# A change to a kernel

A Trainium2 kernel in Tile for eight cores. Each change is traced through the code before it is run; then its result is given, and at the end why.

## The inputs

From the reference program:

~~~python
kernel_name = 'mk_seq_preln_d1_jaxref_r8_9bf31f'
~~~

The reference program's inputs, by name, type and shape, before any split over the cores:

~~~text
L0_attn_hidden_states: bfloat16 [8, 512, 128]
L0_attn_Wq: bfloat16 [128, 512]
L0_attn_Wk: bfloat16 [128, 512]
L0_attn_Wv: bfloat16 [128, 512]
L0_attn_Wbeta: bfloat16 [128, 64]
L0_attn_Wtg: bfloat16 [128, 64]
L0_attn_mode_logits: bfloat16 [8, 8]
L0_attn_log_decay: bfloat16 [8, 8]
L0_attn_omega_log_scale: bfloat16 [8, 8]
L0_attn_Wg: bfloat16 [128, 512]
L0_attn_Wo: bfloat16 [512, 128]
L0_ffn_gate_w: bfloat16 [8, 128]
L0_ffn_w13_weight: bfloat16 [8, 512, 128]
L0_ffn_w2_weight: bfloat16 [8, 128, 256]
~~~

## The kernel

This version passes the check below.

~~~python
import math
from concourse import mybir
import concourse.bass as bass
from concourse.kernels.custom_comms.mesh import tile_mesh_allgather_device, tile_mesh_alltoall_device
F32 = mybir.dt.float32
BF = mybir.dt.bfloat16
I32 = mybir.dt.int32
ALU = mybir.AluOpType
AF = mybir.ActivationFunctionType
AX = mybir.AxisListType
R8 = ("core_a", "core_b", "hbm")
GROUPS = [list(range(8))]
def input_shard_spec():
    return {
        "L0_attn_Wq": (None, R8),
        "L0_attn_Wk": (None, R8),
        "L0_attn_Wv": (None, R8),
        "L0_attn_Wg": (None, R8),
        "L0_attn_Wbeta": (None, R8),
        "L0_attn_Wtg": (None, R8),
        "L0_attn_mode_logits": (R8, None),
        "L0_attn_log_decay": (R8, None),
        "L0_attn_omega_log_scale": (R8, None),
    }
def kernel(tc, ins, outs):
    nc = tc.nc
    class Engine:
        def __init__(self, eng):
            self.eng, self.pin = eng, False
        def __getattr__(self, name):
            call = getattr(self.eng, name)
            def made(*args, **kw):
                ins = call(*args, **kw)
                if self.pin:
                    tc.keep_in_program_order(ins)
                return ins
            return made
    V, A, P, T = Engine(nc.vector), Engine(nc.scalar), Engine(nc.gpsimd), Engine(nc.tensor)
    PE = T
    x_in = ins["L0_attn_hidden_states"]
    out = outs[0]
    from contextlib import ExitStack
    with tc.psum_pool(name="ps", bufs=2) as psp, ExitStack() as stack, ExitStack() as phase:
        BATCH = ((0, 2), (2, 1), (3, 1))
        CST = ("XB0", "XB1", "vsel", "zer", "eps5", "idf", "idb", "mine0", "mine1", "mine2")
        WRK = ("kg", "qg", "Kd", "gC", "PT", "XT", "S0", "S1", "Sg0", "Sg1", "r", "u", "Vn", "gT", "NA", "X", "xtmp", "M")
        pools = {n: stack.enter_context(tc.sbuf_pool(name=n, bufs=b)) for n, b in (("cst", 1), ("wrk", 2))}
        for n, b in (("rcst", 1), ("rwrk", 2)):
            pools[n] = phase.enter_context(tc.sbuf_pool(name=n, bufs=b))
        _nm = [0]
        def ct(shape, dt, name):
            return pools["cst" if name in CST else "rcst"].tile(shape, dt, name=name)
        def wt(shape, dt, tag, bufs=2):
            _nm[0] += 1
            return pools["wrk" if tag in WRK else "rwrk"].tile(shape, dt, name="%s_%d" % (tag, _nm[0]), tag=tag, bufs=bufs)
        PSB = {"a": 2, "b": 1, "c": 2, "d": 2, "e": 1}
        def pt(tag, dt=F32, cols=512):
            _nm[0] += 1
            return psp.tile([128, cols], dt, name="ps%s_%d" % (tag, _nm[0]), tag="ps" + tag, bufs=PSB[tag])
        def mm(o, l, r, start=True, stop=True):
            return PE.matmul(o, l, r, start=start, stop=stop, skip_group_check=True)
        xt = {}
        def load_x(c4):
            t = wt([128, 8, 128], BF, "xt", 1)
            nc.sync.dma_start(out=t[:], in_=x_in[:, c4 * 128:(c4 + 1) * 128, :].rearrange("b t d -> t b d"))
            xt[c4] = t
        Wq = ct([128, 2, 64], BF, "Wq")
        Wk = ct([128, 2, 64], BF, "Wk")
        Wv = ct([128, 64], BF, "Wv")
        Wg = ct([128, 64], BF, "Wg")
        Wgt = ct([128, 16], BF, "Wgt")
        par = ct([128, 24], BF, "par")
        for j, n in enumerate(("mode_logits", "log_decay", "omega_log_scale")):
            nc.scalar.dma_start(out=par[:, j * 8:j * 8 + 8], in_=ins["L0_attn_" + n][0:1, :].to_broadcast([128, 8]))
        load_x(0)
        for w, n in ((Wq, "Wq"), (Wk, "Wk")):
            nc.sync.dma_start(out=w[:, 0, :], in_=ins["L0_attn_" + n][:, :])
            nc.sync.dma_start(out=w[:, 1, :], in_=ins["L0_attn_" + n][:, :])
        nc.sync.dma_start(out=Wv[:], in_=ins["L0_attn_Wv"][:, :])
        nc.sync.dma_start(out=Wg[:], in_=ins["L0_attn_Wg"][:, :])
        nc.scalar.dma_start(out=Wgt[:, 0:8], in_=ins["L0_attn_Wtg"][:, :])
        nc.scalar.dma_start(out=Wgt[:, 8:16], in_=ins["L0_attn_Wbeta"][:, :])
        load_x(1)
        eps6 = ct([128, 1], F32, "eps6")
        P.memset(eps6[:], 1e-6)
        eps5 = ct([128, 1], F32, "eps5")
        P.memset(eps5[:], 1e-5)
        pidx = ct([128, 1], I32, "pidx")
        for q in range(4):
            P.iota(pidx[32 * q:32 * q + 32], pattern=[[0, 1]], base=0, channel_multiplier=1)
        tpi = wt([128, 512], I32, "kg", 8)
        P.iota(tpi[:], pattern=[[1, 512]], base=0, channel_multiplier=0)
        idf = ct([128, 128], F32, "idf")
        P.memset(idf[:], 1.0)
        P.affine_select(out=idf[:], in_=idf[:], pattern=[[-1, 128]], compare_op=ALU.is_equal, fill=0.0, base=0, channel_multiplier=1)
        idb = ct([128, 128], BF, "idb")
        P.tensor_copy(idb[:], idf[:])
        tri = ct([128, 128], F32, "tri")
        P.memset(tri[:], 1.0)
        P.affine_select(out=tri[:], in_=tri[:], pattern=[[1, 128]], compare_op=ALU.is_ge, fill=0.0, base=0, channel_multiplier=-1)
        t4 = tri[:].rearrange("p (a b) -> p a b", a=4)
        P.affine_select(out=t4, in_=t4, pattern=[[-32, 4], [0, 32]], compare_op=ALU.is_ge, fill=0.0, base=0, channel_multiplier=1)
        P.affine_select(out=t4, in_=t4, pattern=[[32, 4], [0, 32]], compare_op=ALU.is_ge, fill=0.0, base=31, channel_multiplier=-1)
        ntri = ct([128, 128], F32, "ntri")
        P.tensor_scalar(ntri[:], tri[:], -1.0, None, op0=ALU.mult)
        perm = ct([128, 2, 2, 32], BF, "perm")
        id4 = idb[:].rearrange("p (a h b) -> p a h b", a=2, h=2)
        P.tensor_copy(perm[:, :, 0, :], id4[:, :, 1, :])
        P.tensor_scalar(perm[:, :, 1, :], id4[:, :, 0, :], -1.0, None, op0=ALU.mult)
        half = ct([128, 128], BF, "half")
        P.memset(half[:], 0.5)
        zer = ct([128, 128], BF, "zer")
        P.memset(zer[:], 0.0)
        selE = []
        for mp2 in range(2):
            s = ct([128, 128], BF, "selE%d" % mp2)[64:72]
            P.memset(s, 1.0)
            s2 = s.rearrange("p (a b) -> p a b", a=2)
            P.affine_select(out=s2, in_=s2, pattern=[[-2, 2], [0, 64]], compare_op=ALU.is_ge, fill=0.0, base=-4 * mp2, channel_multiplier=1)
            P.affine_select(out=s2, in_=s2, pattern=[[2, 2], [0, 64]], compare_op=ALU.is_ge, fill=0.0, base=1 + 4 * mp2, channel_multiplier=-1)
            selE.append(s)
        base = ct([128, 32], BF, "base")
        P.memset(base[:], 0.0)
        bm = base[96:128]
        P.affine_select(out=bm, in_=bm, pattern=[[1, 32]], compare_op=ALU.is_ge, fill=-30000.0, base=0, channel_multiplier=-1)
        RH = [ct([128, 16, 4, 32], BF, "RH%d" % i) for i in range(2)]
        for t in RH:
            for h in range(2):
                d = t[32 * h:32 * h + 32].rearrange("p q c t -> p q (c t)")
                V.tensor_copy(d, idb[32 * h:32 * h + 32, 32 * h:32 * h + 16].unsqueeze(2).to_broadcast([32, 16, 128]))
            V.tensor_copy(t[96:128].rearrange("p q c t -> p (q c) t"), base[96:128, :].unsqueeze(1).to_broadcast([32, 64, 32]))
        LA = ct([128, 16, 128], BF, "LA")
        P.memset(LA[0:64], 0.0)
        sg = ct([128, 128], BF, "sg")
        P.memset(sg[:], 0.0)
        g8 = sg[64:72]
        P.memset(g8, 1.0)
        s4 = g8.rearrange("p (a b) -> p a b", a=4)
        P.affine_select(out=s4, in_=s4, pattern=[[-2, 4], [0, 32]], compare_op=ALU.is_ge, fill=0.0, base=0, channel_multiplier=1)
        P.affine_select(out=s4, in_=s4, pattern=[[2, 4], [0, 32]], compare_op=ALU.is_ge, fill=0.0, base=1, channel_multiplier=-1)
        P.tensor_copy(sg[96:128].rearrange("p (a b) -> p a b", a=4), idb[96:128, 96:128].unsqueeze(1).to_broadcast([32, 4, 32]))
        V.tensor_copy(LA[64:128], sg[64:128].unsqueeze(1).to_broadcast([64, 16, 128]))
        for t in RH:
            V.memset(t[64:96], 0.0)
        RG = {}
        NB = 2
        kqI = []
        for i in range(NB):
            t = ct([128, 33, 64], BF, "kqI%d" % i)
            kqI.append(t)
        def fill_ident():
            for t in kqI:
                for h in range(2):
                    V.tensor_copy(t[64 * h:64 * h + 64, 32, :], idb[64 * h:64 * h + 64, 64 * h:64 * h + 64])
        A.preload_act_table_set("natural_log_exp_and_others")
        def ln_rows(src, dst, nt, order=None):
            st = wt([128, nt, 6], F32, "bst")
            mv = wt([128, nt, 2], F32, "bmv")
            for i in range(nt):
                V.bn_stats(st[:, i, :], src[:, i, :])
            for i in range(nt):
                V.bn_aggr(mv[:, i, :], st[:, i, :])
            with order or ExitStack():
                A.activation(mv[:, :, 1], mv[:, :, 1], AF.Ln, bias=eps5[:])
                A.activation(mv[:, :, 1], mv[:, :, 1], AF.Exp, scale=-0.5)
            for i in range(nt):
                V.tensor_scalar(dst[:, i, :], src[:, i, :], mv[:, i, 0:1], mv[:, i, 1:2], op0=ALU.subtract, op1=ALU.mult)
        def norm_x(c4, late=False):
            xn = wt([128, 8, 128], BF, "xn", 1)
            ln_rows(xt[c4], xn, 8, tc.issue_after(relog.ins) if late and c4 < 2 else None)
            return xn
        normed = {0: norm_x(0)}
        parf = ct([128, 24], F32, "parf")
        V.tensor_copy(parf[:], par[:])
        mx = ct([128, 1], F32, "mx")
        V.tensor_reduce(mx[:], parf[:, 0:8], axis=AX.X, op=ALU.max)
        we = ct([128, 8], F32, "we")
        V.tensor_scalar(we[:], parf[:, 0:8], mx[:], None, op0=ALU.subtract)
        A.activation(we[:], we[:], AF.Exp)
        wsum = ct([128, 1], F32, "wsum")
        V.tensor_reduce(wsum[:], we[:], axis=AX.X, op=ALU.add)
        V.reciprocal(wsum[:], wsum[:])
        V.tensor_scalar(we[:], we[:], wsum[:], 0.125, op0=ALU.mult, op1=ALU.mult)
        vsel = ct([128, 2, 4, 4, 32], BF, "vsel")
        for m in range(8):
            V.tensor_scalar(vsel[:, m // 4, :, m % 4, :], idb[:].rearrange("p (c t) -> p c t", c=4), we[:, m:m + 1], -1.0, op0=ALU.mult, op1=ALU.mult)
        lrho = ct([128, 8], F32, "lrho")
        lt = ct([128, 8], F32, "lt")
        A.activation(lt[:], parf[:, 8:16], AF.Abs)
        A.activation(lt[:], lt[:], AF.Exp, scale=-1.0)
        A.activation(lt[:], lt[:], AF.Ln, bias=1.0)
        V.tensor_scalar(lrho[:], parf[:, 8:16], -1.0, 0.0, op0=ALU.mult, op1=ALU.min)
        V.tensor_tensor(out=lrho[:], in0=lrho[:], in1=lt[:], op=ALU.subtract)
        pf = ct([128, 1], F32, "pf")
        V.tensor_copy(pf[:], pidx[:])
        V.tensor_scalar(pf[:], pf[:], -math.log(10000.0) / 32.0, None, op0=ALU.mult)
        freq = ct([128, 2, 2], F32, "freq")
        for h in range(2):
            sl = slice(64 * h, 64 * h + 64)
            V.tensor_copy(freq[sl], parf[sl, 16:24].rearrange("p (mq mp m2) -> p m2 mp mq", mq=2, mp=2)[:, h])
        A.activation(freq[:], freq[:], AF.Exp, bias=pf[:])
        V.tensor_scalar(freq[:], freq[:], 1.0 / (2.0 * math.pi), None, op0=ALU.mult)
        fr = freq[:].rearrange("p a b -> p (a b)")
        tpf = wt([128, 512], F32, "qg", 9)
        V.tensor_copy(tpf[:], tpi[:])
        cosk = ct([128, 4, 512], BF, "cosk")
        sink = ct([128, 4, 512], BF, "sink")
        MAGIC = 12582912.0
        M4 = [128, 4, 128]
        hs_ = []
        for c4 in range(4):
            ts = slice(c4 * 128, c4 * 128 + 128)
            u = wt(M4, F32, "kg", 8)
            E = V if c4 < 2 else P
            E.tensor_tensor(out=u[:], in0=tpf[:, ts].unsqueeze(1).to_broadcast(M4), in1=fr.unsqueeze(2).to_broadcast(M4), op=ALU.mult)
            n = wt(M4, F32, "qg", 9)
            E.tensor_scalar(n[:], u[:], MAGIC, MAGIC, op0=ALU.add, op1=ALU.subtract)
            E.tensor_tensor(out=u[:], in0=u[:], in1=n[:], op=ALU.subtract)
            h_ = wt(M4, F32, "Kd", 8)
            i1 = A.activation(h_[:], u[:], AF.Sin, scale=math.pi)
            if c4 == 0:
                tc.keep_in_program_order(i1)
            A.activation(sink[:, :, ts], u[:], AF.Sin, scale=2.0 * math.pi)
            hs_.append(h_)
        def trig_cos(c4):
            ts = slice(c4 * 128, c4 * 128 + 128)
            h_ = hs_[c4]
            V.tensor_tensor(out=h_[:], in0=h_[:], in1=h_[:], op=ALU.mult)
            V.tensor_scalar(cosk[:, :, ts], h_[:], -2.0, 1.0, op0=ALU.mult, op1=ALU.add)
        def trig_rest(i):
            trig_cos(i + 1)
        relog = A.preload_act_table_set("natural_log_exp_and_others")
        tc.keep_in_program_order(relog)
        trig_cos(0)
        Vn, gT = {}, {}
        mine = [ct([64, 8, n * 128], BF, "mine%d" % i) for i, (_, n) in enumerate(BATCH)]
        qk = {}
        from contextlib import nullcontext
        def after(c4):
            return tc.issue_after(relog.ins) if c4 < 2 else nullcontext()
        def project(c4):
            if c4 in normed:
                xn = normed.pop(c4)
            else:
                xn = wt([128, 8, 128], BF, "xn", 1)
                st = wt([128, 8, 6], F32, "bst")
                mv = wt([128, 8, 2], F32, "bmv")
                for i in range(8):
                    V.bn_stats(st[:, i, :], xt[c4][:, i, :])
                    if i == 3:
                        yield
                for i in range(8):
                    V.bn_aggr(mv[:, i, :], st[:, i, :])
                with after(c4):
                    A.activation(mv[:, :, 1], mv[:, :, 1], AF.Ln, bias=eps5[:])
                with after(c4):
                    A.activation(mv[:, :, 1], mv[:, :, 1], AF.Exp, scale=-0.5)
                yield
                for i in range(8):
                    V.tensor_scalar(xn[:, i, :], xt[c4][:, i, :], mv[:, i, 0:1], mv[:, i, 1:2], op0=ALU.subtract, op1=ALU.mult)
                    if i == 3:
                        yield
            yield
            xT = wt([128, 8, 128], BF, "xT", 1)
            t1, t2 = ("c", "d") if c4 < 2 else ("a", "b")
            tp = pt("d" if c4 < 2 else "a", BF, 1024)
            for b in range(8):
                T.transpose(tp[:, b * 128:(b + 1) * 128], xn[:, b, :], idb[:])
            A.copy(xT[:].rearrange("p b t -> p (b t)"), tp[:])
            yield
            zp = pt("a")
            for b in range(8):
                mm(zp[:, b * 16:b * 16 + 16], xT[:, b, :], Wgt[:])
            z = zp[:, 0:128]
            ls = wt([128, 128], F32, "ls", 1)
            mn = wt([128, 128], F32, "mn", 1)
            A.activation(ls[:], z, AF.Abs)
            with after(c4):
                A.activation(ls[:], ls[:], AF.Exp, scale=-1.0)
            with after(c4):
                A.activation(ls[:], ls[:], AF.Ln, bias=1.0)
            V.scalar_tensor_tensor(out=mn[:], in0=z, scalar=0.0, in1=ls[:], op0=ALU.min, op1=ALU.subtract)
            mv = mn[:].rearrange("p (b k mq m4) -> p k mq m4 b", b=8, k=2, mq=2)
            gl = wt([128, 2, 4, 2, 8], F32, "gl", 1)
            for mq in range(2):
                V.tensor_tensor(out=gl[:, 0, :, mq, :], in0=mv[:, 0, mq], in1=lrho[:, 4 * mq:4 * mq + 4].unsqueeze(2).to_broadcast([128, 4, 8]), op=ALU.add)
                V.tensor_copy(gl[:, 1, :, mq, :], mv[:, 1, mq])
            g2 = gl[:, 0].rearrange("p a b c -> p (a b c)")
            b2 = gl[:, 1].rearrange("p a b c -> p (a b c)")
            V.tensor_scalar(g2, g2, math.log(1e-6), None, op0=ALU.max)
            yield
            res = {}
            first = True
            for n, W in (("k", Wk), ("q", Wq)):
                kn = wt([128, 8, 128], BF, n + "n", 2)
                ksw = wt([128, 8, 128], BF, n + "sw", 2)
                knf = kn[:].rearrange("p b t -> p (b t)")
                kwf = ksw[:].rearrange("p b t -> p (b t)")
                res[n] = (kn, ksw)
                for h in range(2):
                    cs = slice(512 * h, 512 * h + 512)
                    p1 = pt(t1)
                    mm(p1[:], W[:].rearrange("p a b -> p (a b)"), xT[:, 4 * h:4 * h + 4, :].rearrange("p b t -> p (b t)"))
                    sq = wt([128, 512], BF, "sq", 1)
                    A.activation(sq[:], p1[:], AF.Square)
                    yield
                    if first:
                        first = False
                        gp = pt("b")
                        mm(gp[0:64, 0:128], g2, tri[:])
                        mm(gp[0:64, 128:256], b2, idf[:], True, False)
                        mm(gp[0:64, 128:256], g2, ntri[:], False, True)
                        rh = RG[c4] = RH[c4 % 2]
                        hl = wt([64, 2, 256], BF, "hl", 1)
                        A.copy(hl[:, 0, :], gp[0:64, 0:256])
                        V.tensor_tensor(out=hl[:, 1, :], in0=gp[0:64, 0:256], in1=hl[:, 0, :], op=ALU.subtract)
                        for sp in range(2):
                            nc.sync.dma_start(out=rh[64 + sp:72:2].rearrange("p q c t -> p q (c t)"), in_=hl[:, sp, 0:128])
                        for sp in range(2):
                            for m4 in range(4):
                                src = hl[16 * m4:16 * m4 + 16, sp, 128:256].rearrange("q (c t) -> q c t", c=4)
                                dst = LA[32 * sp:32 * sp + 16, c4 * 4:c4 * 4 + 4, 32 * m4:32 * m4 + 32]
                                nc.sync.dma_start(out=dst, in_=src)
                        yield
                    p2 = pt(t2)
                    mm(p2[:], half[:], sq[:])
                    rn = wt([128, 512], F32, "rn", 1)
                    with after(c4):
                        A.activation(rn[:], p2[:], AF.Ln, bias=eps6[:])
                    with after(c4):
                        A.activation(rn[:], rn[:], AF.Exp, scale=-0.5)
                    V.tensor_tensor(out=knf[:, cs], in0=p1[:], in1=rn[:], op=ALU.mult)
                    yield
                    p3 = pt(t2)
                    mm(p3[:], perm[:].rearrange("p a h b -> p (a h b)"), knf[:, cs])
                    A.copy(kwf[:, cs], p3[:])
                    yield
            qk[c4] = res
            vp = pt("a")
            for b in range(8):
                mm(vp[:, b * 64:b * 64 + 64], xT[:, b, :], Wv[:])
            Vn[c4] = wt([128, 512], BF, "Vn", 4)
            A.copy(Vn[c4][:], vp[:])
            yield
            gq = pt("a")
            for h in range(2):
                mm(gq[64 * h:64 * h + 64, :], Wg[:], xT[:, 4 * h:4 * h + 4, :].rearrange("p b t -> p (b t)"))
            eg = wt([128, 512], F32, "eg", 1)
            A.activation(eg[:], gq[:], AF.Abs)
            with after(c4):
                A.activation(eg[:], eg[:], AF.Exp, scale=-1.0)
            with after(c4):
                A.activation(eg[:], eg[:], AF.Ln, bias=1.0)
            V.scalar_tensor_tensor(out=eg[:], in0=gq[:], scalar=0.0, in1=eg[:], op0=ALU.min, op1=ALU.subtract)
            yield
            gT[c4] = wt([128, 512], BF, "gT", 4)
            with after(c4):
                A.activation(gT[c4][:], eg[:], AF.Exp)
        B4 = [128, 4, 8, 32]
        chunk = {}
        group = {}
        def turn(c):
            c4, ci = c // 4, c % 4
            kq = kqI[c % NB]
            ts = slice(c * 32, c * 32 + 32)
            ab = {}
            for n in ("k", "q"):
                kn, ksw = qk[c4][n]
                a = wt(B4, BF, "ra")
                b_ = wt(B4, BF, "rb")
                kb = kn[:, :, ci * 32:ci * 32 + 32].unsqueeze(1).to_broadcast(B4)
                sb = ksw[:, :, ci * 32:ci * 32 + 32].unsqueeze(1).to_broadcast(B4)
                E = V if c < 4 and n == "k" else P
                E.tensor_tensor(out=b_[:], in0=sb, in1=sink[:, :, ts].unsqueeze(2).to_broadcast(B4), op=ALU.mult)
                V.tensor_tensor(out=a[:], in0=kb, in1=cosk[:, :, ts].unsqueeze(2).to_broadcast(B4), op=ALU.mult)
                ab[n] = (a[:].rearrange("p m b t -> p (m b) t"), b_[:].rearrange("p m b t -> p (m b) t"))
                if n == "k":
                    yield
            V.tensor_tensor(out=kq[:, 0:32, 0:32], in0=ab["k"][0], in1=ab["k"][1], op=ALU.add)
            yield
            P.tensor_tensor(out=kq[:, 0:32, 32:64], in0=ab["q"][0], in1=ab["q"][1], op=ALU.add)
            yield
        def pairs(c):
            c4, ci, g = c // 4, c % 4, c // 2
            kq = kqI[c % NB]
            if c % 2 == 0:
                group[g] = (wt([128, 32, 32], BF, "M", 2), wt([128, 32, 32], BF, "PT", 5))
            M, PT = group[g]
            Eb = wt([128, 32, 32], BF, "Eb", 2)
            dp = pt("b")
            mm(dp[:], LA[:, c, :], RG[c4][:, :, ci, :])
            Dp = wt([128, 16, 32], BF, "Dp", 3)
            A.activation(Dp[:].rearrange("p a t -> p (a t)"), dp[:], AF.Exp)
            D31 = wt([128, 16, 2], BF, "D31")
            V.tensor_copy(D31[:], Dp[:, :, 31:32].to_broadcast([128, 16, 2]))
            yield
            Kd = wt([128, 16, 64], BF, "Kd", 8)
            KV = wt([128, 16, 128], BF, "KV", 1)
            kg = wt([128, 32, 32], BF, "kg", 8)
            qg = wt([128, 32, 32], BF, "qg", 9)
            gC = wt([128, 32], BF, "gC", 10)
            def decay(mp2):
                ep = pt("b")
                mm(ep[:], selE[mp2], RG[c4][64:72, :, ci, :])
                A.activation(Eb[:, mp2 * 16:mp2 * 16 + 16, :].rearrange("p a t -> p (a t)"), ep[:], AF.Exp)
            def products(qd):
                mq, bh = qd // 2, qd % 2
                kp = pt("a")
                k3 = kp[:].rearrange("p (a f) -> p a f", a=4)
                for bb in range(4):
                    for m4 in (0, 1, 2, 3):
                        m2, mp2 = m4 % 2, m4 // 2
                        pr = mp2 * 16 + mq * 8 + bh * 4 + bb
                        hs = slice(64 * m2, 64 * m2 + 64)
                        mm(k3[32 * m4:32 * m4 + 32, bb, :], kq[hs, pr, 0:32], kq[hs, pr:33:32 - pr, :])
                A.copy(KV[:, qd * 4:qd * 4 + 4, :].rearrange("p a f -> p (a f)"), kp[:])
            def scale():
                j = slice((c % 2) * 16, (c % 2) * 16 + 16)
                V.tensor_tensor(out=M[:, j, :], in0=KV[:, :, 0:32], in1=Dp[:], op=ALU.mult)
                V.tensor_tensor(out=PT[:, j, :], in0=KV[:, :, 32:64], in1=Dp[:], op=ALU.mult)
                V.tensor_tensor(out=Kd[:].rearrange("p a (f w) -> p a f w", w=2), in0=KV[:, :, 64:128].rearrange("p a (f w) -> p a f w", w=2),
                                in1=D31[:].unsqueeze(2).to_broadcast([128, 16, 32, 2]), op=ALU.mult)
            products(0)
            yield
            decay(0)
            yield
            products(1)
            yield
            decay(1)
            yield
            products(2)
            yield
            products(3)
            V.tensor_tensor(out=kg[:], in0=kq[:, 0:32, 0:32], in1=Eb[:], op=ALU.mult)
            V.tensor_tensor(out=qg[:], in0=kq[:, 0:32, 32:64], in1=Eb[:], op=ALU.mult)
            V.tensor_copy(gC[:], Eb[:, :, 31])
            yield
            scale()
            chunk[c] = dict(kg=kg, qg=qg, gC=gC, Kd=Kd, PT=PT)
            yield
        def solve(c4):
            NA = wt([128, 32, 32, 2], BF, "NA", 1)
            for w in range(2):
                V.transpose(NA[:, :, :, w], group[2 * c4 + w][0][:].rearrange("p j t -> p t j"))
            X = wt([128, 32, 32, 2], BF, "X", 1)
            V.tensor_scalar(X[:], NA[:], -1.0, None, op0=ALU.mult)
            V.memset(X[:].rearrange("p t s w -> p (t s) w")[:, 0:1024:33, :], 1.0)
            for s in range(1, 31):
                nt = 31 - s
                shp = [128, nt, s, 2]
                tmp = wt([128, 512], BF, "xtmp", 1)
                tv = tmp[:, 0:nt * s * 2].rearrange("p (a b w) -> p a b w", a=nt, w=2)
                V.tensor_tensor(out=tv, in0=NA[:, s + 1:, s:s + 1, :].to_broadcast(shp),
                                in1=X[:, s:s + 1, 0:s, :].to_broadcast(shp), op=ALU.mult)
                V.tensor_tensor(out=X[:, s + 1:, 0:s, :], in0=X[:, s + 1:, 0:s, :], in1=tv, op=ALU.subtract)
            for w in range(2):
                XT = wt([128, 32, 32], BF, "XT", 3)
                V.transpose(XT[:].rearrange("p j t -> p t j"), X[:, :, :, w])
                for k in range(2):
                    chunk[c4 * 4 + 2 * w + k]["XT"] = XT
            yield
        XB = [ct([128, 16, 128], BF, "XB%d" % i) for i in range(2)]
        for t in XB:
            P.memset(t[:], 0.0)
        def spread(c):
            j0 = (c % 2) * 16
            for m4 in range(4):
                qs = slice(32 * m4, 32 * m4 + 32)
                nc.sync.dma_start(out=XB[c % 2][qs, :, 32 * m4:32 * m4 + 32], in_=chunk[c]["XT"][qs, j0:j0 + 16, :])
        state = [None, None]
        psO = [None]
        owed = []
        def step(c):
            if c % 4 < 3:
                spread(c + 1)
            ch = chunk[c]
            c4, ci = c // 4, c % 4
            old = list(state)
            live = old[0] is not None
            rs, us, Sg = [None] * 2, [None] * 2, [None] * 2
            for mq in range(2):
                S = old[mq]
                rp = pt("c")
                r3 = rp[:].rearrange("p (b d) -> p b d", b=8)
                mm(rp[:], vsel[:, mq, ci].rearrange("p a t -> p (a t)"), Vn[c4][:], True, not live)
                if live:
                    for b in range(8):
                        for m4 in range(4):
                            m2, mp2 = m4 % 2, m4 // 2
                            hs = slice(64 * m2, 64 * m2 + 64)
                            mm(r3[32 * m4:32 * m4 + 32, b, :], ch["kg"][hs, mp2 * 16 + mq * 8 + b, :], S[hs, mp2 * 8 + b, :], False, True)
                rs[mq] = wt([128, 8, 64], BF, "r")
                A.activation(rs[mq][:].rearrange("p b d -> p (b d)"), rp[:], AF.Copy, scale=-1.0)
                yield
            while owed:
                owed.pop()()
            if ci == 0:
                psO[0] = pt("e")
                mm(psO[0][:], zer[:], vsel[:, 0].rearrange("p c a t -> p (c a t)"), True, False)
            o3 = psO[0][:].rearrange("p (b t) -> p b t", b=4)
            def from_state():
                for mq in range(2):
                    for b in range(8) if live else ():
                        for mp2 in range(2):
                            mm(o3[64 * (b // 4):64 * (b // 4) + 64, b % 4, ci * 32:ci * 32 + 32], old[mq][:, mp2 * 8 + b, :], ch["qg"][:, mp2 * 16 + mq * 8 + b, :], False, True)
            if c == 15:
                from_state()
            for mq in range(2):
                S = old[mq]
                if live and c < 15:
                    Sg[mq] = wt([128, 16, 64], BF, "Sg%d" % mq, 1)
                    for mp2 in range(2):
                        o = mp2 * 16 + mq * 8
                        P.tensor_tensor(out=Sg[mq][:, mp2 * 8:mp2 * 8 + 8, :], in0=S[:, mp2 * 8:mp2 * 8 + 8, :], in1=ch["gC"][:, o:o + 8].unsqueeze(2).to_broadcast([128, 8, 64]), op=ALU.mult)
                up = pt("c")
                u3 = up[:].rearrange("p (b d) -> p b d", b=8)
                for b in range(8):
                    if ci:
                        mm(u3[:, b, :], XB[c % 2][:, mq * 8 + b, :], rs[mq][:, b, :])
                    else:
                        for m4 in range(4):
                            qs = slice(32 * m4, 32 * m4 + 32)
                            mm(u3[qs, b, :], ch["XT"][qs, mq * 8 + b, :], rs[mq][qs, b, :])
                us[mq] = wt([128, 8, 64], BF, "u", 3)
                A.copy(us[mq][:].rearrange("p b d -> p (b d)"), up[:])
                yield
            for mq in range(2 if c < 15 else 0):
                u = us[mq]
                Sn = state[mq] = wt([128, 16, 64], BF, "S%d" % mq)
                for mp2 in range(2):
                    sp = pt("d")
                    s3 = sp[:].rearrange("p (b d) -> p b d", b=8)
                    if live and c < 12:
                        mm(sp[:], idb[:], Sg[mq][:, mp2 * 8:mp2 * 8 + 8, :].rearrange("p b d -> p (b d)"), True, False)
                    for b in range(8):
                        for m2 in range(2):
                            m4 = mp2 * 2 + m2
                            qs = slice(32 * m4, 32 * m4 + 32)
                            mm(s3[64 * m2:64 * m2 + 64, b, :], ch["Kd"][qs, mq * 8 + b, :], u[qs, b, :], not live or c >= 12, True)
                    if c < 12:
                        A.copy(Sn[:, mp2 * 8:mp2 * 8 + 8, :].rearrange("p b d -> p (b d)"), sp[:])
                    else:
                        V.tensor_tensor(out=Sn[:, mp2 * 8:mp2 * 8 + 8, :], in0=s3, in1=Sg[mq][:, mp2 * 8:mp2 * 8 + 8, :], op=ALU.add)
                yield
            def from_chunk():
                for mq in range(2):
                    j0 = (ci % 2) * 16 + mq * 8
                    for b in range(8):
                        mm(o3[64 * (b // 4):64 * (b // 4) + 64, b % 4, ci * 32:ci * 32 + 32], us[mq][:, b, :], ch["PT"][:, j0 + b, :], False, True)
                if ci == 3:
                    for bh in range(2):
                        hs = slice(64 * bh, 64 * bh + 64)
                        m_, o = (mine[0], c4 * 128) if c4 < 2 else (mine[c4 - 1], 0)
                        V.tensor_tensor(out=m_[:, 4 * bh:4 * bh + 4, o:o + 128], in0=o3[hs], in1=gT[c4][hs, :].rearrange("p (b t) -> p b t", b=4), op=ALU.mult)
            def output():
                from_state()
                from_chunk()
            if c == 15:
                from_chunk()
            else:
                owed.append(output)
        def run(*gens):
            for gen in gens:
                for _ in gen:
                    pass
        run(project(0))
        fill_ident()
        for c in range(4):
            run(turn(c), pairs(c))
            if c == 1:
                trig_rest(0)
        run(project(1), solve(0))
        load_x(2)
        trig_rest(1)
        def some(gen, n):
            for _ in range(n):
                next(gen, None)
        p2 = project(2)
        for c in range(4, 7):
            run(turn(c))
            some(p2, 6)
            run(pairs(c))
        trig_rest(2)
        for c in range(9):
            run(step(c))
            if c == 0:
                run(p2)
                load_x(3)
                p3 = project(3)
            run(turn(c + 7))
            if c in (1, 2, 3, 4):
                some(p3, 5)
            run(pairs(c + 7))
            if c % 4 == 0:
                run(solve(c // 4 + 1))
            if c == 4:
                run(p3)
        phase.close()
        for n, b in (("rcst", 1), ("rwrk", 2)):
            pools[n] = stack.enter_context(tc.sbuf_pool(name="f" + n, bufs=b))
        w13s = ct([128, 32, 128], BF, "w13s")
        w2s = ct([128, 8, 256], BF, "w2s")
        Wo = ct([64, 8, 128], BF, "Wo")
        gws = ct([8, 128], BF, "gws")
        w13T = ct([128, 32, 128], BF, "w13T")
        w2T = ct([128, 8, 2, 128], BF, "w2T")
        gwT = ct([128, 8], F32, "gwT")
        xo = ct([128, 4, 128], BF, "xo")
        nc.sync.dma_start(out=w13s[:], in_=ins["L0_ffn_w13_weight"].rearrange("e (k p) d -> p (e k) d", p=128))
        nc.sync.dma_start(out=w2s[:], in_=ins["L0_ffn_w2_weight"].rearrange("e p i -> p e i"))
        nc.sync.dma_start(out=Wo[:], in_=ins["L0_attn_Wo"].rearrange("(h d) n -> d h n", d=64))
        nc.sync.dma_start(out=gws[:], in_=ins["L0_ffn_gate_w"][:, :])
        pid = nc.sync.partition_id()
        nc.sync.dma_start(out=xo[:], in_=x_in[bass.ds(pid, 1), :, :].rearrange("o (n p) d -> p (o n) d", p=128))
        run(step(9))
        for g in range(4):
            tp = pt("a", BF, 1024)
            for i in range(8):
                T.transpose(tp[:, i * 128:i * 128 + 128], w13s[:, g * 8 + i, :], idb[:])
            A.copy(w13T[:, g * 8:g * 8 + 8, :].rearrange("p a b -> p (a b)"), tp[:])
        run(step(10))
        for g in range(2):
            tp = pt("a", BF, 1024)
            for i in range(8):
                e = g * 4 + i // 2
                T.transpose(tp[:, i * 128:i * 128 + 128], w2s[:, e, (i % 2) * 128:(i % 2) * 128 + 128], idb[:])
            A.copy(w2T[:, g * 4:g * 4 + 4].rearrange("p a k b -> p (a k b)"), tp[:])
        tp = pt("b", BF, 1024)
        T.transpose(tp[:, 0:8], gws[:], idb[0:8, 0:8])
        V.tensor_copy(gwT[:], tp[:, 0:8])
        every = [ct([64, 8, n * 128], BF, "every%d" % i) for i, (_, n) in enumerate(BATCH)]
        yall = [ct([128, 8, n * 128], BF, "yall%d" % i) for i, (_, n) in enumerate(BATCH)]
        x1 = ct([128, 4, 128], F32, "x1")
        xn2 = ct([128, 4, 128], F32, "xn2")
        x2f = ct([128, 512], F32, "x2f")
        x2b = ct([128, 512], BF, "x2b")
        cb = ct([128, 4, 8], F32, "cb")
        yo = [ct([128, n * 128], BF, "yo%d" % i) for i, (_, n) in enumerate(BATCH)]
        act = ct([128, 8, 2, 512], BF, "act")
        nhalf = ct([128, 2], F32, "nhalf")
        P.memset(nhalf[:], -0.5)
        los = {}
        for E in (4, 8):
            los[E] = ct([128, E, E], F32, "lo%d" % E)
            P.memset(los[E][:], 1.0)
            P.affine_select(out=los[E][:], in_=los[E][:], pattern=[[1, E], [-1, E]], compare_op=ALU.is_gt, fill=0.0, base=0, channel_multiplier=0)
        def ahead(src, E, nn, name):
            sh = [128, nn, E, E]
            a = src.unsqueeze(2).to_broadcast(sh)
            b = src.unsqueeze(3).to_broadcast(sh)
            gt = ct(sh, F32, name + "gt")
            eq = ct(sh, F32, name + "eq")
            for n in range(nn):
                V.tensor_tensor(out=eq[:, n], in0=a[:, n], in1=b[:, n], op=ALU.is_equal)
                V.tensor_tensor(out=gt[:, n], in0=a[:, n], in1=b[:, n], op=ALU.is_gt)
                V.tensor_tensor(out=eq[:, n], in0=eq[:, n], in1=los[E][:], op=ALU.mult)
            V.tensor_tensor(out=gt[:], in0=gt[:], in1=eq[:], op=ALU.add)
            return gt
        def front(h):
            n0, nn = BATCH[h]
            ns, cs = slice(n0, n0 + nn), slice(n0 * 128, (n0 + nn) * 128)
            w = nn * 128
            ta, tb = ("c", "d") if h == 2 else ("a", "b")
            ap_ = pt(ta)
            for n in range(nn):
                for hd in range(8):
                    wo = mm(ap_[:, n * 128:n * 128 + 128], every[h][:, hd, n * 128:n * 128 + 128], Wo[:, hd, :], hd == 0, hd == 7)
            V.tensor_tensor(out=x1[:, ns].rearrange("p a b -> p (a b)"), in0=ap_[:, 0:w], in1=xo[:, ns].rearrange("p a b -> p (a b)"), op=ALU.add)
            st = wt([128, nn, 6], F32, "bst")
            mv = wt([128, nn, 2], F32, "bmv")
            for n in range(nn):
                V.bn_stats(st[:, n, :], x1[:, n0 + n, :])
            for n in range(nn):
                V.bn_aggr(mv[:, n, :], st[:, n, :])
            V.tensor_scalar(mv[:, :, 1], mv[:, :, 1], 1e-5, None, op0=ALU.add)
            P.tensor_tensor(out=mv[:, :, 1], in0=mv[:, :, 1], in1=nhalf[:, 0:nn], op=ALU.pow)
            for n in range(nn):
                V.tensor_scalar(xn2[:, n0 + n, :], x1[:, n0 + n, :], mv[:, n, 0:1], mv[:, n, 1:2], op0=ALU.subtract, op1=ALU.mult)
            tp2 = pt(tb)
            for n in range(nn):
                T.transpose(tp2[:, n * 128:n * 128 + 128], xn2[:, n0 + n, :], idf[:])
            V.tensor_copy(x2f[:, cs], tp2[:, 0:w])
            A.copy(x2b[:, cs], tp2[:, 0:w])
            lp = pt(ta)
            for n in range(nn):
                mm(lp[:, n * 8:n * 8 + 8], x2f[:, (n0 + n) * 128:(n0 + n) * 128 + 128], gwT[:])
            l3 = lp[:, 0:nn * 8].rearrange("p (n e) -> p n e", n=nn)
            mx4 = ct([128, nn], F32, "mx%d" % h)
            V.tensor_reduce(mx4[:], l3, axis=AX.X, op=ALU.max)
            lg = ct([128, nn, 8], F32, "lg%d" % h)
            V.tensor_copy(lg[:], l3)
            gs = ct([128, nn, 4], F32, "gs%d" % h)
            V.tensor_reduce(gs[:], l3.rearrange("p n (g e) -> p n g e", g=4), axis=AX.X, op=ALU.max)
            sc = ct([128, nn, 8], F32, "sc%d" % h)
            V.tensor_tensor(out=sc[:], in0=lg[:], in1=mx4[:].unsqueeze(2).to_broadcast([128, nn, 8]), op=ALU.subtract)
            A.activation(sc[:], sc[:], AF.Tanh, scale=0.5)
            ga = ahead(gs[:], 4, nn, "gr%d" % h)
            grk = ct([128, nn, 4], F32, "grk%d" % h)
            V.tensor_reduce(grk[:], ga[:], axis=AX.X, op=ALU.add)
            ea = ahead(lg[:], 8, nn, "er%d" % h)
            den = ct([128, nn, 8], F32, "den%d" % h)
            V.tensor_scalar(den[:], sc[:], -1.0, 1.0, op0=ALU.mult, op1=ALU.add)
            V.reciprocal(den[:], den[:])
            V.scalar_tensor_tensor(out=sc[:], in0=sc[:], scalar=1.0, in1=den[:], op0=ALU.add, op1=ALU.mult)
            kp = ct([128, nn, 8], F32, "kp%d" % h)
            V.tensor_scalar(kp[:].rearrange("p n (g i) -> p (n g) i", g=4), grk[:].rearrange("p n g -> p (n g)").unsqueeze(2).to_broadcast([128, nn * 4, 2]), 1.5, None, op0=ALU.is_lt)
            for n in range(nn):
                V.tensor_tensor(out=ea[:, n], in0=ea[:, n], in1=kp[:, n:n + 1, :].to_broadcast([128, 8, 8]), op=ALU.mult)
            V.tensor_tensor(out=sc[:], in0=sc[:], in1=kp[:], op=ALU.mult)
            erk = ct([128, nn, 8], F32, "erk%d" % h)
            V.tensor_reduce(erk[:], ea[:], axis=AX.X, op=ALU.add)
            V.scalar_tensor_tensor(out=sc[:], in0=erk[:], scalar=1.5, in1=sc[:], op0=ALU.is_lt, op1=ALU.mult)
            sm = ct([128, nn], F32, "sm%d" % h)
            V.tensor_reduce(sm[:], sc[:], axis=AX.X, op=ALU.add)
            V.reciprocal(sm[:], sm[:])
            V.tensor_tensor(out=cb[:, ns], in0=sc[:], in1=sm[:].unsqueeze(2).to_broadcast([128, nn, 8]), op=ALU.mult)
            return wo
        def experts(h):
            n0, nn = BATCH[h]
            cs = slice(n0 * 128, (n0 + nn) * 128)
            w = nn * 128
            ne = 512 // w
            tu, ty = ("d", "c") if h == 2 else ("a", "b")
            for e0 in range(0, 8, ne):
                for k in range(2):
                    gp = pt("a")
                    for i in range(ne):
                        mm(gp[:, i * w:i * w + w], w13T[:, (e0 + i) * 4 + k, :], x2b[:, cs])
                    sg = wt([128, ne, w], BF, "sgl", 6)
                    A.activation(sg[:].rearrange("p e w -> p (e w)"), gp[:, 0:ne * w], AF.Silu)
                    upp = pt(tu)
                    for i in range(ne):
                        mm(upp[:, i * w:i * w + w], w13T[:, (e0 + i) * 4 + 2 + k, :], x2b[:, cs])
                    V.tensor_tensor(out=act[:, e0:e0 + ne, k, cs], in0=upp[:, 0:ne * w].rearrange("p (e w) -> p e w", e=ne), in1=sg[:], op=ALU.mult)
            yield
            for n in range(nn):
                acc = [x1[:, n0 + n, :], None]
                for e0 in (0, 4):
                    yp = pt(ty)
                    for i in range(4):
                        for k in range(2):
                            mm(yp[:, i * 128:i * 128 + 128], act[:, e0 + i, k, (n0 + n) * 128:(n0 + n) * 128 + 128], w2T[:, e0 + i, k, :], k == 0, k == 1)
                    for i in range(4):
                        j = i % 2
                        a = wt([128, 128], F32, "acc%d" % j)
                        ys, wgt = yp[:, i * 128:i * 128 + 128], cb[:, n0 + n, e0 + i:e0 + i + 1]
                        if acc[j] is None:
                            V.tensor_scalar(a[:], ys, wgt, None, op0=ALU.mult)
                        else:
                            V.scalar_tensor_tensor(out=a[:], in0=ys, scalar=wgt, in1=acc[j], op0=ALU.mult, op1=ALU.add)
                        acc[j] = a[:]
                V.tensor_tensor(out=yo[h][:, n * 128:n * 128 + 128], in0=acc[0], in1=acc[1], op=ALU.add)
            tile_mesh_allgather_device(tc, yall[h][:], yo[h][:], "R p c -> S p R c", replica_groups=GROUPS)
            for n in range(nn):
                nc.sync.dma_start(out=out[:, (n0 + n) * 128:(n0 + n) * 128 + 128, :].rearrange("r p d -> p r d"), in_=yall[h][:, :, n * 128:n * 128 + 128])
            yield
        def swap(h):
            tile_mesh_alltoall_device(tc, every[h][:], mine[h][:], "R p S c -> S p R c", replica_groups=GROUPS)
        swap(0)
        run(step(11))
        front(0)
        run(step(12))
        swap(1)
        run(experts(0))
        run(step(13))
        front(1)
        run(step(14), step(15))
        swap(2)
        e1 = experts(1)
        next(e1)
        wo = front(2)
        with tc.issue_after(wo.ins):
            run(e1)
        run(experts(2))
~~~

## The check

Each version is built for the chip and then run in the instruction-level simulator with its race detector on. The run must end, and the outputs must be finite and agree with the reference within bounds. A version can fail by a data race, a semaphore race, a deadlock, NaN or inf, wrong values, a read of memory that it has not written, or a refusal by the build. The simulator fills memory that was never written with NaN and refuses most reads of bytes that still belong to an earlier tile. Tile gives a tile its slot at its first write; tiles of one tag take their slots in the order in which the code first writes them, while other ready work may be reordered; a deadlock over slots is found when the kernel is built. The race detector takes semaphore waits and drains, with what follows from them, as order. Queue order serves between TensorE's matmuls and transposes, except in the row-tile case below; on another engine it does not order a compute instruction's write after an earlier compute instruction's read, whatever the distance. It also counts as data races, when nothing orders them, two engines on one PSUM bank and 32-partition quadrant, reads included; two matmuls from different row tiles of one tiling mode into one bank and quadrant; and two Pool instructions in which different Q7 cores both read or both write the same 16 partitions, the cores being counted from each operand's start partition. A wait on an engine's compute instruction covers its earlier compute instructions. Most reads of SBUF or PSUM bytes last written under another tensor's name are refused, padding included.

## Change 1, to the kernel above

~~~diff
--- before.py
+++ after.py
@@ -618,7 +618,6 @@
             for i in range(8):
                 T.transpose(tp[:, i * 128:i * 128 + 128], w13s[:, g * 8 + i, :], idb[:])
             A.copy(w13T[:, g * 8:g * 8 + 8, :].rearrange("p a b -> p (a b)"), tp[:])
-        run(step(10))
         for g in range(2):
             tp = pt("a", BF, 1024)
             for i in range(8):
@@ -757,18 +756,16 @@
         def swap(h):
             tile_mesh_alltoall_device(tc, every[h][:], mine[h][:], "R p S c -> S p R c", replica_groups=GROUPS)
         swap(0)
+        run(step(10))
+        front(0)
         run(step(11))
-        front(0)
-        run(step(12))
         swap(1)
         run(experts(0))
+        run(step(12))
+        front(1)
         run(step(13))
-        front(1)
+        run(experts(1))
         run(step(14), step(15))
         swap(2)
-        e1 = experts(1)
-        next(e1)
-        wo = front(2)
-        with tc.issue_after(wo.ins):
-            run(e1)
+        front(2)
         run(experts(2))
~~~

### Trace

1. Hunks, in order.
 - Hunk 1 drops `run(step(10))` from between the w13 and w2 transposes.
 - Hunk 2a puts `step(10)` after `swap(0)`, then `front(0)`, then `step(11)`, then `swap(1)` and `experts(0)`. It touches `mine0`, `mine1`, `every0`, `every1` and tags psa to pse.
 - Hunk 2b places `step(12)`, `front(1)`, `step(13)`, then the whole of `experts(1)`, before `step(14)`, `step(15)` and `swap(2)`. It touches `mine1`, `mine2`, `yo1`, `yall1`.
 - Hunk 2c calls `front(2)` plainly and removes the `tc.issue_after(wo.ins)` edge.

2. Hunk 1: does anything between the two transposes need step 10? The w2 group uses `tp = pt("a", BF, 1024)`, `w2s`, `idb` and `w2T`. A step uses tags "c", "d" and "e", and chunk tiles. No tile is shared between them. The steps still run in ascending order 9, 10, 11, so `state` and `owed` chain as before; step 10 pops the output that step 9 appended. This hunk is sound.

3. `swap(0)` now precedes step 10. Is `mine[0]` complete? `from_chunk` writes it when `ci == 3` through `m_, o = (mine[0], c4 * 128) if c4 < 2 else (mine[c4 - 1], 0)`. That is chunk 3 (columns 0 to 127) and chunk 7 (columns 128 to 255). For c under 15 the call is deferred: `owed.append(output)`, and it runs at `while owed: owed.pop()()` in the next step. Chunk 3 is written in step 4 and chunk 7 in step 8. Step 8 is inside `for c in range(9)`, so all 256 columns have been written before `swap(0)`.

4. `swap(1)` after step 11: who writes `mine[1]`? BATCH entry 1 is (2, 1), a tile [64, 8, 128] for c4 = 2, that is chunks 8 to 11. The only write is the `V.tensor_tensor(out=m_[:, 4 * bh:4 * bh + 4, o:o + 128], ...)` with c4 = 2, ci = 3, so c = 11.
 - Step 8: output(8) is appended; it has ci = 0 and no `mine` write.
 - Step 9: pops output(8), appends output(9).
 - Step 10: pops output(9), appends output(10).
 - Step 11: pops output(10), which has ci = 2 and no `mine` write; it appends output(11).
 - `swap(1)` is then traced with output(11) still in `owed`.
 - Step 12, traced after `swap(1)` and `experts(0)`, pops output(11) and writes `mine[1]`.

5. Could another line write `mine[1]` earlier? `ct([64, 8, n * 128], BF, "mine%d" % i)` only names the tile; there is no memset of it. A search for `mine` elsewhere gives the `swap` argument and the `m_` choice alone. In the old order step 12 came before `swap(1)`, so the drain of `owed` supplied the data. Now no write stands before the read.

6. Could dependency tracking reorder the write ahead? Dependencies follow traced order. The exchange is traced as a reader with no earlier writer; the write in step 12 becomes a write after that read and waits for it. Scheduling freedom cannot put the write first. The tile has its own name in the "cst" pool with one buffer, so its bytes were written by nothing under that name. The body of `tile_mesh_alltoall_device` is not printed, but its source operand is `mine[h][:]`, so the full tile is what it sends.

7. What would the values do if they were let through? Unwritten bytes hold NaN, so `every[1]`, then `front(1)` and `out` columns 256 to 383, would carry NaN. That comes after the read itself.

8. `mine[2]` (c4 = 3, chunk 15): step 15 has `if c == 15: from_chunk()`, run at once, with output(14) popped inside that step. `swap(2)` follows step 15, so it is well fed.

9. `experts(1)` before step 14: it reads `x2b` columns 256 to 383 and `cb` from `front(1)`, which comes first. Its tags "a" and "b" do not meet the step's "c", "d" and "e". The two "acc" tags rotate as in `experts(0)`. The removed `issue_after` only ordered TensorE work behind `wo` and carried no data; closed.

10. Ranking: one fault, certain on every schedule. `swap(1)` reads `mine[1]` before its only writer, the deferred output of step 11. The forecast is a refused read of never-written memory; NaN in the output is the later consequence, and a refusal by the builder over a tile without a slot is the less likely alternative.

Verdict before the run: it reads memory that it has not written, or goes out of bounds (chance of passing: 3 in 100).

### Result

The version read memory that it had not written, or went out of bounds.

~~~text
concourse.bass_interp.WorkerFailure: Worker process crashed during simulation: 1 (exit code 1), 5 (exit code 1), 7 (exit code 1)
Worker 1 raised RuntimeError: Attempt to read data for sbuf tensor mine1_299 (id: 62) accessed memory that's uninitialized
(The other workers' errors are in this exception's `raised`, and on stderr.)
~~~

## Trying a fix

Step 4 of the trace found this fault. The quoted error, worker 1's own, names sbuf tensor `mine1_299` (id: 62): the tile `mine[1]` that `swap(1)` sends. The repair must run the deferred output of chunk 11 before that exchange, which leaves every moved line in place.

~~~diff
--- before.py
+++ after.py
@@ -760,4 +760,6 @@
         front(0)
         run(step(11))
+        while owed:
+            owed.pop()()
         swap(1)
         run(experts(0))
~~~

Both halves of `mine[1]` are now written before `swap(1)`. After `step(11)` the drained output has its state, `us`, `PT`, `gT` and PSUM tile, and `step(12)` finds `owed` empty before it takes the next tag "e" tile. No tile is added. The remaining risk is a fault that the first one hid: the new order of `experts(1)` and its allgather ahead of `swap(2)`, or slots around `front(2)`. Tags and data flow look sound, so passing is likely. Chance of passing: 85 in 100.

The patched version passed the check.

The pass confirms the cause; a chip was not tried. The patch cures the fault: chunk 11's output is traced before the exchange, and every moved line stays. It gives up the deferral of that one output, whose matmuls are now traced before `experts(0)` and all of `step(12)`. The run tested the whole change together and proves no hunk alone. Placing `swap(1)` after `run(step(12))` would also supply the write, untested in this form.

## Why change 1 failed

The deciding rule comes from the code, namely the one-step deferral of a chunk's output, together with the stated refusal of unwritten reads. Before the change, `run(step(12))` stood ahead of `swap(1)` and drained `owed` for it. A chip would be harmed too: by the traced order each core would send old SBUF bytes in place of the attention output of its chunks 8 to 11 (not run).

The trace in hindsight. The forecast was right, and for the right cause. Step 4 decided it, with the count of `owed` through steps 8 to 11; steps 5 and 6 hold as well and close the ways out. Step 2 is false in one point: it says that no tile is shared, but step 10 also reads `idb`, in `mm(sp[:], idb[:], Sg[mq][:, mp2 * 8:mp2 * 8 + 8, :]...)` for c < 12. Both sides only read it, so the conclusion of step 2 stands. The search in step 5 leaves out the names in `CST`, which only choose the pool and write nothing, so its conclusion stands too.

The first result settles the alternative left in step 10, a refusal by the builder over a tile without a slot: the kernel was built and the simulator refused the read. The NaN of step 7 was not reached. The body of `tile_mesh_alltoall_device` is not printed; step 6 rested on its operand, and the first result shows that the tile `mine1` was indeed read, though not how much of it. The trace named no second fault, and the patched version showed none: its run passed with `experts(1)` whole before `swap(2)` and without the `tc.issue_after(wo.ins)` edge.

To carry over. When a call that consumes a buffer is moved earlier among steps that defer work, trace which step actually runs the deferred write, since here the data of step 11 exists only once `owed` has been drained, which the code did in step 12.
